# A change to a kernel

A Trainium2 kernel in raw Bass for eight cores. Each change is traced through the code before it is run; then its result is given, and at the end why.

## The inputs

From the reference program:

~~~python
kernel_name = 'mk_macaron_d1_jaxref_1024_153f2c'
def setup_inputs(seed: int = 0):
    np.random.seed(seed)
    _w = jnp.asarray
    def _L0_attn_setup():
        import jax, jax.numpy as jnp
        import numpy as np
        B, S, D = (4, 4096, 1024)
        C = 8.0
        key = jax.random.key(seed)
        k_x, k_wa, k_wx, k_ba, k_bx, k_lam = jax.random.split(key, 6)
        x = jax.random.normal(k_x, (B, S, D), dtype=jnp.float32)
        std = 1.0 / np.sqrt(D)
        Wa = jax.random.normal(k_wa, (D, D), dtype=jnp.float32) * std
        Wx = jax.random.normal(k_wx, (D, D), dtype=jnp.float32) * std
        ba = jax.random.normal(k_ba, (D,), dtype=jnp.float32) * 0.02
        bx = jax.random.normal(k_bx, (D,), dtype=jnp.float32) * 0.02
        u = jax.random.uniform(k_lam, (D,), dtype=jnp.float32, minval=0.9, maxval=0.999)
        Lam = -jnp.log(jnp.power(u, -1.0 / C) - 1.0)
        return {'x': x, 'Wa': Wa, 'Wx': Wx, 'ba': ba, 'bx': bx, 'Lam': Lam}
    _L0_attn_in = _L0_attn_setup()
    def _L0_ffn_setup():
        import jax, jax.numpy as jnp
        import numpy as np
        EPS = 1e-05
        def rmsnorm(x):
            return x * jax.lax.rsqrt(jnp.mean(x * x, axis=-1, keepdims=True) + EPS)
        def act_quant(x):
            scale = 127.0 / jnp.clip(jnp.max(jnp.abs(x), axis=-1, keepdims=True), 1e-05)
            q = jnp.clip(jnp.round(x * scale), -128.0, 127.0) / scale
            return x + jax.lax.stop_gradient(q - x)
        def weight_quant(w):
            scale = 1.0 / jnp.clip(jnp.mean(jnp.abs(w)), 1e-05)
            q = jnp.clip(jnp.round(w * scale), -1.0, 1.0) / scale
            return w + jax.lax.stop_gradient(q - w)
        def bitlinear(x, w, b):
            xq = act_quant(rmsnorm(x))
            wq = weight_quant(w)
            return jnp.einsum('bsd,fd->bsf', xq, wq) + b
        key = jax.random.key(seed)
        k0, k1, k2 = jax.random.split(key, 3)
        B, S, D, F = (2, 8192, 1024, 4096)
        x = jax.random.normal(k0, (B, S, D), dtype=jnp.float32)
        w1 = jax.random.normal(k1, (F, D), dtype=jnp.float32) * (1.0 / np.sqrt(D))
        b1 = jnp.zeros((F,), dtype=jnp.float32)
        w2 = jax.random.normal(k2, (D, F), dtype=jnp.float32) * (1.0 / np.sqrt(F))
        b2 = jnp.zeros((D,), dtype=jnp.float32)
        return {'x': x, 'w1': w1, 'b1': b1, 'w2': w2, 'b2': b2}
    _L0_ffn_in = _L0_ffn_setup()
    _d = {
        "L0_attn_x": _L0_attn_in["x"],
        "L0_attn_Wa": _L0_attn_in["Wa"],
        "L0_attn_Wx": _L0_attn_in["Wx"],
        "L0_attn_ba": _L0_attn_in["ba"],
        "L0_attn_bx": _L0_attn_in["bx"],
        "L0_attn_Lam": _L0_attn_in["Lam"],
        "L0_ffn_w1": _L0_ffn_in["w1"],
        "L0_ffn_b1": _L0_ffn_in["b1"],
        "L0_ffn_w2": _L0_ffn_in["w2"],
        "L0_ffn_b2": _L0_ffn_in["b2"],
    }
    _x0 = _d["L0_attn_x"]
    _d["L0_attn_x"] = jax.random.normal(jax.random.fold_in(jax.random.key(seed), 1), (16, 4096, 1024), dtype=_x0.dtype)
    del _x0
    return _d
~~~

## The kernel

This version passes the check below. Parts that the changes do not touch are left out, as marked.

~~~python
import numpy as np
import ml_dtypes
from contextlib import ExitStack
import concourse.bass as bass
import concourse.mybir as mybir
from concourse.bass_utils import run_bass_kernel_spmd
F32 = mybir.dt.float32
BF16 = mybir.dt.bfloat16
F16 = mybir.dt.float16
F8 = mybir.dt.float8e4
I8 = mybir.dt.int8
AF = mybir.ActivationFunctionType
ALU = mybir.AluOpType
AX = mybir.AxisListType
D = 1024
F = 4096
NCORES = 8
EPS = 1e-5
C_GRIF = 8.0
ENGINES = ("sync", "tensor", "vector", "scalar", "gpsimd")
class Sched:
    DONE = {"tensor": "sT", "vector": "sV", "scalar": "sS", "gpsimd": "sG"}
    def __init__(self, nc, semnames):
        self.nc = nc
        self.sems = {}
        self.count = {n: 0 for n in semnames}
        self.semnames = semnames
        self.q = {e: [] for e in ENGINES}
        self.entry = {}
    def make_sems(self, stack):
        for n in self.semnames:
            self.sems[n] = stack.enter_context(self.nc.semaphore(n))
    def fence(self, toks):
        self.entry = {e: list(toks) for e in ENGINES}
    def queue(self, eng, fn, sem, n, waits):
        waits = [w for w in list(waits) + self.entry.pop(eng, []) if w is not None]
        for s, v in waits:
            if v > self.count[s]:
                raise AssertionError(f"wait on future {s}: {v} > {self.count[s]}")
        self.q[eng].append((tuple(waits), fn, sem, n))
        self.count[sem] += n
        return (sem, self.count[sem])
    def put(self, eng, fn, waits=()):
        return self.queue(eng, fn, self.DONE[eng], 1, waits)
    def dma(self, sem, dst, src, waits=()):
        return self.queue("sync", lambda q: q.dma_start(dst, src), sem, 16, waits)
    def tok(self, sem):
        return (sem, self.count[sem])
    def flush(self, block):
# ... lines 50 to 53 left out
            def body(engine, ops=ops):
                passed = {}
                for waits, fn, sem, n in ops:
                    for s, v in waits:
                        if passed.get(s, 0) >= v:
                            continue
                        engine.wait_ge(self.sems[s], v)
                        passed[s] = v
                    fn(engine).then_inc(self.sems[sem], n)
            getattr(block, eng)(body)
        self.q = {e: [] for e in ENGINES}
def build_program(B_core=2, S_seq=4096):
    NTOK = B_core * S_seq
    GPERSEQ = S_seq // 128
    nc = bass.Bass("TRN2", target_bir_lowering=False)
    x_in = nc.dram_tensor("L0_attn_x", [B_core, S_seq, D], F32, kind="ExternalInput").ap()
    wa_in = nc.dram_tensor("L0_attn_Wa", [D, D], F32, kind="ExternalInput").ap()
    wx_in = nc.dram_tensor("L0_attn_Wx", [D, D], F32, kind="ExternalInput").ap()
    ba_in = nc.dram_tensor("L0_attn_ba", [D], F32, kind="ExternalInput").ap()
    bx_in = nc.dram_tensor("L0_attn_bx", [D], F32, kind="ExternalInput").ap()
    lam_in = nc.dram_tensor("L0_attn_Lam", [D], F32, kind="ExternalInput").ap()
    w1_in = nc.dram_tensor("L0_ffn_w1", [F, D], F32, kind="ExternalInput").ap()
    b1_in = nc.dram_tensor("L0_ffn_b1", [F], F32, kind="ExternalInput").ap()
    w2_in = nc.dram_tensor("L0_ffn_w2", [D, F], F32, kind="ExternalInput").ap()
    b2_in = nc.dram_tensor("L0_ffn_b2", [D], F32, kind="ExternalInput").ap()
    id_f_in = nc.dram_tensor("ident_f32", [128, 128], F32, kind="ExternalInput").ap()
    nc.dram_tensor("ident_f16", [128, 128], F16, kind="ExternalInput")
    id_b_in = nc.dram_tensor("ident_bf16", [128, 128], BF16, kind="ExternalInput").ap()
    y_out = nc.dram_tensor("y", [B_core, S_seq, D], F32, kind="ExternalOutput").ap()
    xs1 = nc.dram_tensor("xs1", [B_core, S_seq, D], F32, kind="Internal").ap()
    xs2 = nc.dram_tensor("xs2", [B_core, S_seq, D], F32, kind="Internal").ap()
    wg = nc.dram_tensor("wg", [8, 128, 2 * D], BF16, kind="Internal").ap()
    sch = Sched(nc, ["sC", "sW", "sLA", "sLB", "sOA", "sOB", "sGL", "sGO", "sWA", "sWB", "sWC",
                     "sT", "sV", "sS", "sG"]
                + [f"sR{i}" for i in range(34)] + [f"sH{i}" for i in range(6)])
    put, dma = sch.put, sch.dma
    def gtile(g):
        return g // GPERSEQ, (g % GPERSEQ) * 128
    with ExitStack() as top:
        sch.make_sems(top)
        sb = lambda name, shape, dt=F32: top.enter_context(nc.sbuf_tensor(name, shape, dt))
        w1T = sb("w1T", [128, 8 * F], F8)
        w2T = sb("w2T", [128, 32 * D], F8)
        ident_f = sb("ident_f", [128, 128])
        ident_b = sb("ident_b", [128, 128], BF16)
        nhalf = sb("nhalf", [128, 1])
        coef_h = sb("coef_h", [128, 8])
        ba_h = sb("ba_h", [128, 8])
        bx_h = sb("bx_h", [128, 8])
        carry = sb("carry", [128, 8])
        wM1 = sb("wM1", [128, 1])
        wM2h = sb("wM2h", [128, 1])
        sw1 = sb("sw1", [128, 1])
        sw2 = sb("sw2", [128, 1])
        def weights(early):
            NB = 26
            with ExitStack() as ph:
                psb = lambda n, shape, dt=F32: ph.enter_context(
                    nc.sbuf_tensor("p0" + n, shape, dt))
                ring = [psb(f"_ring{i}", [128, 1024]) for i in range(NB)]
                junk = psb("_junk", [128, 1024], BF16)
                t8 = [psb(f"_t8{i}", [128, 1024], I8) for i in range(4)]
                ones = psb("_ones", [128, 128])
                sums = psb("_sums", [128, 64])
                tot = psb("_tot", [128, 4])
                vec8 = [psb(f"_vec{i}", [8, 128]) for i in range(3)]
                pq = [ph.enter_context(nc.psum_tensor(f"p0_q{i}", [128, 1024], BF16))
                      for i in range(4)]
                pc = ph.enter_context(nc.psum_tensor("p0_c", [128, 512], F32))
                buf = [r[:] for r in ring]
                buf += [w2T[:, i * 4096:(i + 1) * 4096].bitcast(F32) for i in range(8)]
                put("vector", lambda v: v.memset(nhalf[:], -0.5))
                t_ones = put("vector", lambda v: v.memset(ones[:], 1.0))
                slot_free = [None] * len(buf)
                slot_load = [None] * len(buf)
                issued = [0]
                st = {}
                def load_to(i, src):
                    slot_load[i] = dma(f"sR{i}", buf[i], src, [slot_free[i], slot_load[i]])
                    return i, slot_load[i]
                def fetch(src):
                    i = issued[0] % NB
                    issued[0] += 1
                    return load_to(i, src) + (issued[0],)
                def abs_sum(i, ld, n):
                    if n % 2 == 0:
                        t = put("scalar", lambda s: s.activation(
                            junk[:], buf[i], AF.Abs, accum_out=sums[:, n:n + 1]),
                            waits=[ld, st.get("junk")])
                        st["junk"] = t
                    else:
                        t = put("vector", lambda v: v.tensor_reduce(
                            sums[:, n:n + 1], buf[i], axis=AX.X, op=ALU.add,
                            apply_absolute_value=True), waits=[ld])
                    slot_free[i] = t
                    st["sum" + t[0]] = t
                def mean(n0, sw, wm, deq, c):
                    a = put("vector", lambda v: v.reduce_sum(
                        tot[:, c:c + 1], sums[:, n0:n0 + 32], axis=AX.X),
                        waits=[st["sumsS"], st["sumsV"]])
                    a = put("tensor", lambda t: t.matmul(
                        pc[:, c:c + 1], ones[:], tot[:, c:c + 1], start=True, stop=True),
                        waits=[a, t_ones])
                    a = put("vector", lambda v: v.tensor_scalar(
                        tot[:, c + 2:c + 3], pc[:, c:c + 1], 1.0 / (F * D), EPS,
                        op0=ALU.mult, op1=ALU.max), waits=[a])
                    st["pc"] = a
                    t_s = put("vector", lambda v: v.reciprocal(sw[:], tot[:, c + 2:c + 3]),
                              waits=[a])
                    put("vector", lambda v: v.tensor_single_scalar(
                        wm[:], tot[:, c + 2:c + 3], deq, op=ALU.mult), waits=[a])
                    return t_s
                def ternary(i, ld, sw, t_s, n, dst, on_vector):
                    b = n % 4
                    t_q = put("vector", lambda v: v.tensor_single_scalar(
                        t8[b][:], buf[i], sw[:], op=ALU.mult),
                        waits=[ld, t_s, st.get("tmm%d" % b)])
                    slot_free[i] = t_q
                    words = t8[b][:].bitcast(BF16)
                    for k in range(4):
                        t_m = put("tensor", lambda t, k=k: t.transpose(
                            pq[b][:, k * 128:(k + 1) * 128],
                            words[:, k * 128:(k + 1) * 128], ident_b[:]),
                            waits=[t_q, t_c, st.get("tev%d" % b)] if k == 0 else [])
                    st["tmm%d" % b] = t_m
                    src = pq[b][:, 0:512].bitcast(I8).rearrange("p (k c i) -> p k i c", k=4, i=2)
                    out = dst.rearrange("p (k i) c -> p k i c", i=2)
                    if on_vector:
                        t_e = put("vector", lambda v: v.tensor_scalar(
                            out, src, 1.0, -1.0, op0=ALU.min, op1=ALU.max,
                            saturate=False), waits=[t_m])
                    else:
                        t_e = put("scalar", lambda s: s.activation(
                            out, src, AF.Sign, saturate=False), waits=[t_m])
                    st["tev%d" % b] = t_e
                w1r = w1T[:].rearrange("p (k f) -> p k f", k=8)
                w2r = w2T[:].rearrange("p (k d) -> p k d", k=32)
                def rows1(c):
                    return w1_in[c * 128:(c + 1) * 128, :]
                def rows2(c):
                    d, f = c // 4 * 128, c % 4 * 1024
                    return w2_in[d:d + 128, f:f + 1024]
                def dst1(c):
                    return w1r[:, :, c * 128:(c + 1) * 128]
                def dst2(c):
                    db, fq = c // 4, c % 4
                    return w2r[:, fq * 8:(fq + 1) * 8, db * 128:(db + 1) * 128]
                held = {}
                for c in range(32):
                    held[c] = load_to(NB + c, rows1(c)) if c < 8 else fetch(rows1(c))[:2]
                    abs_sum(*held[c], c)
                dma("sC", ident_f[:], id_f_in)
                dma("sC", ident_b[:], id_b_in)
                for i, vin in enumerate((lam_in, ba_in, bx_in)):
                    dma("sC", vec8[i][:], vin.rearrange("(c p) -> c p", p=128))
                t_c = sch.tok("sC")
                t_s1 = mean(0, sw1, wM1, 1.0 / 127.0, 0)
                n = 0
                held2 = {}
                for c in list(range(8, 32)) + list(range(8)):
                    ternary(*held[c], sw1, t_s1, n, dst1(c), n % 8 == 7)
                    held2[n] = fetch(rows2(n))
                    abs_sum(*held2[n][:2], 32 + n)
                    n += 1
                for i, (dst, mul) in enumerate(((coef_h, 1.0), (ba_h, 0.5), (bx_h, 0.5))):
                    t_v = put("tensor", lambda t, i=i: t.transpose(
                        pc[:, 8 + i * 8:16 + i * 8], vec8[i][:], ident_f[0:8, 0:8]),
                        waits=[t_c, st["pc"]])
                    t_v = put("vector", lambda v, i=i, dst=dst, mul=mul:
                              v.tensor_single_scalar(dst[:], pc[:, 8 + i * 8:16 + i * 8],
                                                     mul, op=ALU.mult), waits=[t_v])
                    st["pc"] = t_v
                    if i == 0:
                        t_l = t_v
                t_l = put("scalar", lambda s: s.activation(
                    coef_h[:], coef_h[:], AF.Exp, scale=-1.0), waits=[t_l])
                t_l = put("scalar", lambda s: s.activation(
                    coef_h[:], coef_h[:], AF.Ln, bias=1.0), waits=[t_l])
                put("vector", lambda v: v.tensor_single_scalar(
                    coef_h[:], coef_h[:], -0.5 * C_GRIF, op=ALU.mult), waits=[t_l])
                early()
                t_s2 = mean(32, sw2, wM2h, 0.5 / 127.0, 1)
                late = [c for c in range(32) if issued[0] - held2[c][2] < NB]
                again = [c for c in range(32) if c not in late]
                for c in late:
                    ternary(*held2[c][:2], sw2, t_s2, n, dst2(c), n % 3 == 2)
                    n += 1
                    if again:
                        e = again.pop(0)
                        held2[e] = fetch(rows2(e))
                        late.append(e)
            return [sch.tok(s) for s in ("sT", "sV", "sS")]
        def plan():
            n_tiles = NTOK // 128
            n1 = n3 = 0
            slots = []
            while n3 < n_tiles:
                i = len(slots)
                due = n1 < n_tiles and 1 + 3 * (n1 // 2) - (n1 % 2 == 0) <= i
                if not due and n3 < n_tiles and i >= 5 + 3 * (n3 // 2) + 6 and n3 < n1:
                    slots.append((3, n3))
                    n3 += 1
                elif n1 < n_tiles:
                    slots.append((1, n1))
                    n1 += 1
                else:
                    slots.append(None)
            return slots
        def stream_phase():
            NX = 4
            NW = 3
            TW = 256
            NG = NTOK // TW
            PERSEQ = S_seq // TW
            slots = plan()
            tiles = [s for s in slots if s is not None]
            tile_at = {}
            for j, s in enumerate(slots):
                if s is not None:
                    tile_at[j] = len(tile_at)
            with ExitStack() as ph:
                psb = lambda n, shape, dt=F32: ph.enter_context(nc.sbuf_tensor(n, shape, dt))
                b2c = psb("f_b2c", [128, D])
                xb = [psb(f"f_xb{i}", [128, D]) for i in range(NX)]
                xc = psb("f_xc", [128, D])
                q1 = psb("f_q1", [128, D], I8)
                q1T = [psb(f"f_q1T{i}", [128, D], F16) for i in range(2)]
                bnb = psb("f_bnb", [128, 12])
                cols = [psb(f"f_col{i}", [128, 32]) for i in range(3)]
                aux = [ph.enter_context(nc.psum_tensor(f"aux{i}", [128, 512], F32))
                       for i in range(2)]
                with nc.Block("stream") as blk:
                    T = [dict() for _ in tiles]
                    G = [dict() for _ in range(NG)]
# ... lines 288 to 293 left out
                    def tile(j):
                        return tile_at.get(j)
                    def before(n, k):
                        return T[n - k] if n >= k else {}
                    def next_aux():
                        i = aux_n[0] % 2
                        aux_n[0] += 1
                        return i
                    def col(n, i, w=1):
                        return cols[n % 3][:, i:i + w]
                    MEAN, VAR, MX1, S1, VV, KK, C1, GM, MX2, S2, SQ, MS, RS, C2 = (
                        0, 1, 2, 3, 4, 5, 6, 8, 12, 13, 14, 16, 17, 18)
                    def load(n):
                        kind, m = tiles[n]
                        waits = [before(n, NX).get("stored"), before(n, 2).get("load")]
                        if kind == 3:
                            waits.append(G[m // 2]["stored"])
                        b, r = gtile(m)
                        T[n]["load"] = dma("sLA" if n % 2 == 0 else "sLB", xb[n % NX][:],
                                           (x_in if kind == 1 else xs2)[b, r:r + 128, :], waits)
                    def stats(n):
                        tj = T[n]
                        x = xb[n % NX]
                        prev3 = before(n, 3)
                        put("vector", lambda v: v.bn_stats(bnb[:, 0:6], x[:, 0:512]),
                            waits=[tj["load"], before(n, 1).get("mv")])
                        a = put("vector", lambda v: v.bn_stats(bnb[:, 6:12], x[:, 512:1024]))
                        mv = put("vector", lambda v: v.bn_aggr(col(n, MEAN, 2), bnb[:]),
                                 waits=[a, prev3.get("out"), prev3.get("c2"), prev3.get("q2")])
                        tj["mv"] = mv
                        tj["xc"] = put("vector", lambda v: v.tensor_single_scalar(
                            xc[:], x[:], col(n, MEAN), op=ALU.subtract),
                            waits=[mv, before(n, 1).get("q1")])
                        tj["xb2"] = put("gpsimd", lambda g: g.tensor_tensor(
                            x[:], x[:], b2c[:], op=ALU.add), waits=tok_b2 + [tj["xc"]])
                    def quant1(n):
                        tj = T[n]
                        mx = put("vector", lambda v: v.reduce_max(
                            col(n, MX1), xc[:], axis=AX.X, apply_absolute_value=True),
                            waits=[tj["xc"]])
                        a = put("vector", lambda v: v.tensor_scalar(
                            col(n, S1), col(n, MX1), 1e-10, 1.0 / 127.0,
                            op0=ALU.max, op1=ALU.mult), waits=[mx])
                        s1 = put("vector", lambda v: v.reciprocal(col(n, S1), col(n, S1)),
                                 waits=[a])
                        tj["q1"] = put("scalar", lambda s: s.activation(
                            q1[:], xc[:], AF.Copy, scale=col(n, S1)),
                            waits=[s1, before(n, 1).get("t1")])
                        a = put("gpsimd", lambda g: g.tensor_scalar(
                            col(n, VV), col(n, VAR), 1.0 + EPS, EPS * EPS,
                            op0=ALU.mult, op1=ALU.add), waits=[tj["mv"]])
                        a = put("gpsimd", lambda g: g.tensor_tensor(
                            col(n, KK), col(n, VV), nhalf[:], op=ALU.pow), waits=[a])
                        a = put("gpsimd", lambda g: g.tensor_scalar(
                            col(n, C1), col(n, MX1), col(n, KK), EPS,
                            op0=ALU.mult, op1=ALU.max), waits=[a, mx])
                        tj["c1"] = put("gpsimd", lambda g: g.tensor_tensor(
                            col(n, C1), col(n, C1), wM1[:], op=ALU.mult), waits=[a])
                    def transp(src, blocks, dst, waits_pe, waits_act):
                        i = next_aux()
                        words = src.bitcast(BF16)
                        out = aux[i][:].bitcast(BF16)
                        for c in range(blocks):
                            a = put("tensor", lambda t, c=c: t.transpose(
                                out[:, c * 128:(c + 1) * 128],
                                words[:, c * 128:(c + 1) * 128], ident_b[:]),
                                waits=(waits_pe + aux_free[i]) if c == 0 else [])
                        pair = out[:, 0:blocks * 128].bitcast(I8).rearrange(
                            "p (c t i) -> p c i t", t=128, i=2)
# ... lines 363 to 367 left out
                    def t1(n):
                        T[n]["t1"], T[n]["q1T"] = transp(
                            q1[:], 4, q1T[n % 2][:], [T[n]["q1"]], [before(n, 2).get("mm1")])
                    def mm1(n, p):
                        tj = T[n]
                        i = p % 2
# ... lines 374 to 382 left out
                        tj["mm1"] = a
                    def evict1(n, p):
                        tj = T[n]
                        prev = before(n, 1)
                        i = p % 2
                        sl = slice(p * 1024, (p + 1) * 1024)
                        ev = put("vector", lambda v: v.scalar_tensor_tensor(
                            hg[:, sl], pm[i][:], col(n, C1), b1c[:, sl],
                            op0=ALU.mult, op1=ALU.add),
                            waits=[tj["mm1"], tj["c1"], prev.get("q2"), prev.get("sq"), tok_b1])
                        pm_free[i] = ev
                        tj["gelu%d" % p] = put("scalar", lambda s: s.activation(
                            hg[:, sl], hg[:, sl], AF.Gelu), waits=[ev])
                    def gmax(n, p):
                        sl = slice(p * 1024, (p + 1) * 1024)
                        T[n]["gm"] = put("vector", lambda v: v.reduce_max(
                            col(n, GM + p), hg[:, sl], axis=AX.X, apply_absolute_value=True),
                            waits=[T[n]["gelu%d" % p]])
                    def square(n, hf):
                        tj = T[n]
                        sl = slice(hf * 2048, (hf + 1) * 2048)
                        tj["sq"] = put("scalar", lambda s: s.activation(
                            sqj[:], hg[:, sl], AF.Square, accum_out=col(n, SQ + hf)),
                            waits=[tj["gelu%d" % (2 * hf + 1)], tj.get("sq"),
                                   before(n, 1).get("sq")])
                    def scale2(n):
                        tj = T[n]
                        mx = put("vector", lambda v: v.reduce_max(
                            col(n, MX2), col(n, GM, 4), axis=AX.X), waits=[tj["gm"]])
                        a = put("vector", lambda v: v.tensor_scalar(
                            col(n, S2), col(n, MX2), 1e-5 * EPS ** 0.5, 1.0 / 127.0,
                            op0=ALU.max, op1=ALU.mult), waits=[mx])
                        tj["s2"] = put("vector", lambda v: v.reciprocal(
                            col(n, S2), col(n, S2)), waits=[a])
                        tj["mx2"] = mx
                    def quant2(n, p):
                        sl = slice(p * 1024, (p + 1) * 1024)
                        T[n]["q2"] = put("vector", lambda v: v.tensor_single_scalar(
                            q2[:, sl], hg[:, sl], col(n, S2), op=ALU.mult),
                            waits=[T[n]["s2"], before(n, 1).get("t2")])
                    def scale2b(n):
                        tj = T[n]
                        a = put("gpsimd", lambda g: g.tensor_tensor(
                            col(n, MS), col(n, SQ), col(n, SQ + 1), op=ALU.add),
                            waits=[tj["sq"]])
                        a = put("gpsimd", lambda g: g.tensor_scalar(
                            col(n, MS), col(n, MS), 1.0 / F, EPS, op0=ALU.mult, op1=ALU.add),
# ... lines 430 to 432 left out
                        a = put("gpsimd", lambda g: g.tensor_scalar(
                            col(n, C2), col(n, MX2), col(n, RS), EPS,
                            op0=ALU.mult, op1=ALU.max), waits=[a, tj["mx2"]])
                        tj["c2"] = put("gpsimd", lambda g: g.tensor_tensor(
                            col(n, C2), col(n, C2), wM2h[:], op=ALU.mult), waits=[a])
                    def t2(n, g):
                        T[n]["t2"], T[n]["q2T%d" % g] = transp(
                            q2[:, g * 2048:(g + 1) * 2048], 8,
                            q2T[:, g * 2048:(g + 1) * 2048],
                            [T[n]["q2"]], [before(n, 1).get("mm2")])
# ... lines 443 to 469 left out
                            done1[m] = tj["stored"]
                    gate_prep = {}
                    def g_before(t):
                        return G[t - 1] if t >= 1 else gate_prep
                    def gate_fetch(u):
                        src, c = (wa_in, wx_in)[u // 8], u % 8
                        gate_prep["load%d" % u] = dma(
                            "sH%d" % (u % 6), raw[u % 6], src[c * 128:(c + 1) * 128, :],
                            [gate_prep.get("load%d" % (u - 6)), gate_prep.get("cast%d" % (u - 6))])
                    def gate_piece(u):
                        i = next_aux()
                        h = u % 2
                        a = put("vector", lambda v: v.tensor_copy(half16[h], raw[u % 6]),
                                waits=[gate_prep["load%d" % u], gate_prep.get("tr%d" % (u - 2))])
                        gate_prep["cast%d" % u] = a
                        out = aux[i][:].bitcast(BF16)
                        for k in range(8):
                            b = put("tensor", lambda t, k=k: t.transpose(
                                out[:, k * 128:(k + 1) * 128],
                                half16[h][:, k * 128:(k + 1) * 128], ident_b[:]),
                                waits=[a] + aux_free[i] if k == 0 else [])
                        gate_prep["tr%d" % u] = b
                        e = put("scalar", lambda s: s.copy(staged[h], out),
                                waits=[b, gate_prep.get("wg%d" % (u - 2))])
                        aux_free[i] = [e]
                        gate_prep["wg%d" % u] = dma(
                            "sWA" if h == 0 else "sWB",
                            wg[u % 8, :, u // 8 * D:(u // 8 + 1) * D], staged[h],
                            [e, gate_prep.get("wg%d" % (u - 2))])
                        gate_prep["scan0"] = gate_prep["scan1"] = a
                        gate_prep["gates"] = b
                        if u + 6 < 16:
                            gate_fetch(u + 6)
                    def g_rows(ap, t):
                        b, r = gtile(2 * t)
                        return ap[b, r:r + TW, :].rearrange("(m p) d -> p m d", p=128)
                    def g_load(t):
                        waits = [done1[2 * t], done1[2 * t + 1], g_before(t).get("load")]
                        if t >= 2:
                            waits.append(G[t - 2]["stored"])
                        G[t]["load"] = dma("sGL", xg[t % 2][:].rearrange("p (m d) -> p m d", m=2),
                                           g_rows(xs1, t), waits)
                    wg_load = [None] * NW
                    wg_free = [None] * NW
                    def g_weights(t, c):
                        i = (8 * t + c) % NW
                        wg_load[i] = dma(("sWA", "sWB", "sWC")[i], gw[i][:], wg[c],
                                         [wg_free[i], wg_load[i], gate_prep["wg14"],
                                          gate_prep["wg15"]])
                    def g_stats(t, m):
# ... lines 520 to 522 left out
                        put("vector", lambda v: v.bn_stats(gbn[:, o:o + 6], x[:, 0:512]),
                            waits=[G[t]["load"], g_before(t).get("mv%d" % m)])
                        a = put("vector", lambda v: v.bn_stats(gbn[:, o + 6:o + 12],
                                                               x[:, 512:1024]))
# ... lines 527 to 533 left out
                    def g_norm(t, m):
                        x = xg[t % 2][:, m * D:(m + 1) * D]
                        cl = gcol[m]
                        last = G[t].get("tin0") if m == 1 else g_before(t).get("tin1")
                        G[t]["xn%d" % m] = put("vector", lambda v: v.tensor_scalar(
                            xn[:], x, cl[:, 0:1], cl[:, 3:4],
                            op0=ALU.subtract, op1=ALU.mult),
                            waits=[G[t]["rs%d" % m], last])
                    def g_tr_in(t, m, h):
                        i = next_aux()
                        for c in range(4):
                            k = h * 4 + c
                            a = put("tensor", lambda q, c=c, k=k: q.transpose(
                                aux[i][:, c * 128:(c + 1) * 128],
                                xn[:, k * 128:(k + 1) * 128], ident_f[:]),
                                waits=[G[t]["xn%d" % m]] + aux_free[i] if c == 0 else [])
                        G[t]["tin%d" % m] = a
                        src = aux[i][:].rearrange("p (k w) -> p k w", k=4)
# ... lines 552 to 588 left out
                    def half(h):
                        return slice(h * 4 * TW, (h + 1) * 4 * TW)
                    def g_decay(t, h):
                        for c in range(4 * h, 4 * h + 4):
                            sl = slice(c * TW, (c + 1) * TW)
                            a = put("scalar", lambda s, sl=sl, c=c: s.activation(
                                ar[:, sl], ar[:, sl], AF.Exp, scale=coef_h[:, c:c + 1],
                                bias=coef_h[:, c:c + 1]), waits=[G[t]["bi%d" % h]])
                        G[t]["a%d" % h] = a
                    def g_root(t, h):
                        last = G[t].get("b0") if h == 1 else g_before(t).get("b1")
                        a = put("scalar", lambda s: s.activation(
                            sq[:], ar[:, half(h)], AF.Square),
                            waits=[G[t]["a%d" % h], last, gate_prep["wg14"], gate_prep["wg15"]])
                        G[t]["s%d" % h] = put("scalar", lambda s: s.activation(
                            sq[:], sq[:], AF.Sqrt, scale=-0.25, bias=0.25), waits=[a])
                    def g_gated(t, h):
                        G[t]["p%d" % h] = put("vector", lambda v: v.scalar_tensor_tensor(
                            bi[:, half(h)], bi[:, half(h)], 1.0, xnT[:, half(h)],
                            op0=ALU.add, op1=ALU.mult),
                            waits=[G[t]["bi%d" % h], G[t]["xnT%d" % h]])
# ... lines 610 to 626 left out
                    def g_tr_out(t, m, h):
                        i = next_aux()
                        for c in range(4):
                            o = (h * 4 + c) * TW + m * 128
                            a = put("tensor", lambda q, c=c, o=o: q.transpose(
                                aux[i][:, c * 128:(c + 1) * 128],
                                xnT[:, o:o + 128], ident_f[:]),
                                waits=[G[t]["scan%d" % h]] + aux_free[i] if c == 0 else [])
                        G[t]["tout%d" % h] = a
                        o = m * D + h * 512
                        x = xg[t % 2]
                        e = put("vector", lambda v: v.tensor_tensor(
                            x[:, o:o + 512], aux[i][:], x[:, o:o + 512], op=ALU.add),
                            waits=[a, G[t]["xn%d" % m]])
                        aux_free[i] = [e]
                        G[t]["added"] = e
                    def g_store(t):
                        G[t]["stored"] = dma("sGO", g_rows(xs2, t),
                                             xg[t % 2][:].rearrange("p (m d) -> p m d", m=2),
                                             [G[t]["added"], g_before(t).get("stored")])
                    def recur(j, at):
                        if j < 4 and at >= 0:
                            gate_piece(4 * j + at)
                        if j == 4 and at == 0:
                            for c in range(NW):
                                g_weights(0, c)
                        if j < 2:
                            return
                        t, stage = (j - 5) // 3, (j - 5) % 3
                        live = 0 <= t < NG
                        if stage == 0:
                            if at == -1 and 1 <= t <= NG:
                                g_tr_out(t - 1, 0, 1)
                                g_tr_out(t - 1, 1, 1)
                                g_store(t - 1)
                            if live and at == 0:
                                g_tr_in(t, 0, 0)
                            if live and at == 1:
                                g_tr_in(t, 0, 1)
                                g_norm(t, 1)
                            if live and at == 2:
                                g_tr_in(t, 1, 0)
                            if live and at == 3:
                                g_tr_in(t, 1, 1)
                            if at == 3 and t + 1 < NG:
                                g_load(t + 1)
                        elif stage == 1:
                            if live and at >= 0:
                                for c in ((0, 1, 2), (3, 4, 5), (6, 7), ())[at]:
                                    g_gate(t, c)
                            if live and at == 1:
                                g_gated(t, 0)
                                g_decay(t, 0)
                                g_root(t, 0)
                            if at in (0, 1) and t + 1 < NG:
                                g_stats(t + 1, at)
                            if at == 2 and t + 1 < NG:
                                g_norm(t + 1, 0)
                            if live and at == 2:
                                g_scan(t, 0)
                        elif live:
                            if at == -1:
                                g_decay(t, 1)
                                g_gated(t, 1)
                            if at == 0:
                                g_root(t, 1)
                            if at == 1:
                                g_scan(t, 1)
                            if at == 2:
                                g_tr_out(t, 0, 0)
                                g_tr_out(t, 1, 0)
                    def ahead(j):
                        if tile(j) is not None:
                            load(tile(j))
                    def early():
                        ahead(0)
                        ahead(1)
                        dma("sC", b2c[:], bass.AP(b2_in.tensor, 0, [[0, 128], [1, D]]))
                        tok_b2.append(put("gpsimd", lambda g: g.tensor_single_scalar(
                            b2c[:], b2c[:], 0.5, op=ALU.mult), waits=[sch.tok("sC")]))
                        stats(0)
                        quant1(0)
                        t1(0)
                    sch.fence(weights(early))
                    b1c = psb("f_b1c", [128, F])
                    hg = psb("f_h", [128, F])
                    sqj = psb("f_sqj", [128, 2048], BF16)
                    q2 = psb("f_q2", [128, F], I8)
                    q2T = psb("f_q2T", [128, F], F16)
                    xg = [psb(f"g_xg{i}", [128, 2 * D]) for i in range(2)]
                    xn = psb("g_xn", [128, D])
                    xnT = psb("g_xnT", [128, 8 * TW])
                    xnB = psb("g_xnB", [128, 8 * TW], BF16)
                    ar = psb("g_ar", [128, 8 * TW])
# ... lines 721 to 724 left out
                    gcol = [psb(f"g_col{i}", [128, 8]) for i in range(2)]
                    pm = [ph.enter_context(nc.psum_tensor(f"f_pm{i}", [128, 1024], F32))
                          for i in range(2)]
                    po = ph.enter_context(nc.psum_tensor("f_po", [128, 1024], F32))
                    xnT_r = xnT[:].rearrange("p (k w) -> p k w", k=8)
                    xnB_r = xnB[:].rearrange("p (k w) -> p k w", k=8)
                    raw = [r[:, i * D:(i + 1) * D] for r in (xnT, ar, bi) for i in range(2)]
                    half16 = [xnB[:, i * D:(i + 1) * D] for i in range(2)]
                    staged = [sq[:].bitcast(BF16)[:, i * D:(i + 1) * D] for i in range(2)]
                    dma("sC", b1c[:], bass.AP(b1_in.tensor, 0, [[0, 128], [1, F]]))
                    tok_b1 = sch.tok("sC")
                    for u in range(len(raw)):
                        gate_fetch(u)
                    for j in range(len(slots) + 1):
                        cur, nxt, pre = tile(j), tile(j + 1), tile(j - 1)
                        ahead(j + 2)
                        if cur is not None:
                            mm1(cur, 0)
                            evict1(cur, 0)
                        if nxt is not None:
# ... lines 745 to 790 left out
        with nc.Block("fin") as blk:
            @blk.sync
            def _(q):
                for s in ("sOA", "sOB", "sGO"):
                    q.wait_ge(sch.sems[s], sch.count[s])
                q.nop()
    return nc
_NC_CACHE = {}
def _get_nc(B_core, S_seq):
    key = (B_core, S_seq)
    if key not in _NC_CACHE:
        _NC_CACHE[key] = build_program(B_core, S_seq)
    return _NC_CACHE[key]
def kernel(L0_attn_x, L0_attn_Wa, L0_attn_Wx, L0_attn_ba, L0_attn_bx, L0_attn_Lam,
           L0_ffn_w1, L0_ffn_b1, L0_ffn_w2, L0_ffn_b2):
    x = np.ascontiguousarray(np.asarray(L0_attn_x, dtype=np.float32))
    B, S, _ = x.shape
# ... lines 808 to 832 left out
~~~

## The check

Each version is built for the chip and then run in the instruction-level simulator with its race detector on. The run must end, and the outputs must be finite and agree with the reference within bounds. A version can fail by a data race, a semaphore race, a deadlock, NaN or inf, wrong values, a read of memory that it has not written, or a refusal by the build. The simulator fills memory that was never written with NaN and refuses most reads of bytes that still belong to an earlier tile.

## Change 1, to the kernel above

~~~diff
--- before.py
+++ after.py
@@ -85,7 +85,7 @@
     wg = nc.dram_tensor("wg", [8, 128, 2 * D], BF16, kind="Internal").ap()
     sch = Sched(nc, ["sC", "sW", "sLA", "sLB", "sOA", "sOB", "sGL", "sGO", "sWA", "sWB", "sWC",
                      "sT", "sV", "sS", "sG"]
-                + [f"sR{i}" for i in range(34)] + [f"sH{i}" for i in range(6)])
+                + [f"sR{i}" for i in range(32)] + [f"sH{i}" for i in range(6)])
     put, dma = sch.put, sch.dma
     def gtile(g):
         return g // GPERSEQ, (g % GPERSEQ) * 128
@@ -105,8 +105,9 @@
         wM2h = sb("wM2h", [128, 1])
         sw1 = sb("sw1", [128, 1])
         sw2 = sb("sw2", [128, 1])
-        def weights(early):
-            NB = 26
+        def weights(spare, begin, early):
+            NB = 22
+            LAG = 6
             with ExitStack() as ph:
                 psb = lambda n, shape, dt=F32: ph.enter_context(
                     nc.sbuf_tensor("p0" + n, shape, dt))
@@ -122,6 +123,7 @@
                 pc = ph.enter_context(nc.psum_tensor("p0_c", [128, 512], F32))
                 buf = [r[:] for r in ring]
                 buf += [w2T[:, i * 4096:(i + 1) * 4096].bitcast(F32) for i in range(8)]
+                buf += spare
                 put("vector", lambda v: v.memset(nhalf[:], -0.5))
                 t_ones = put("vector", lambda v: v.memset(ones[:], 1.0))
                 slot_free = [None] * len(buf)
@@ -163,7 +165,7 @@
                     put("vector", lambda v: v.tensor_single_scalar(
                         wm[:], tot[:, c + 2:c + 3], deq, op=ALU.mult), waits=[a])
                     return t_s
-                def ternary(i, ld, sw, t_s, n, dst, on_vector):
+                def rounded(i, ld, sw, t_s, n):
                     b = n % 4
                     t_q = put("vector", lambda v: v.tensor_single_scalar(
                         t8[b][:], buf[i], sw[:], op=ALU.mult),
@@ -176,15 +178,17 @@
                             words[:, k * 128:(k + 1) * 128], ident_b[:]),
                             waits=[t_q, t_c, st.get("tev%d" % b)] if k == 0 else [])
                     st["tmm%d" % b] = t_m
+                def clipped(n, dst, on_vector):
+                    b = n % 4
                     src = pq[b][:, 0:512].bitcast(I8).rearrange("p (k c i) -> p k i c", k=4, i=2)
                     out = dst.rearrange("p (k i) c -> p k i c", i=2)
                     if on_vector:
                         t_e = put("vector", lambda v: v.tensor_scalar(
                             out, src, 1.0, -1.0, op0=ALU.min, op1=ALU.max,
-                            saturate=False), waits=[t_m])
+                            saturate=False), waits=[st["tmm%d" % b]])
                     else:
                         t_e = put("scalar", lambda s: s.activation(
-                            out, src, AF.Sign, saturate=False), waits=[t_m])
+                            out, src, AF.Sign, saturate=False), waits=[st["tmm%d" % b]])
                     st["tev%d" % b] = t_e
                 w1r = w1T[:].rearrange("p (k f) -> p k f", k=8)
                 w2r = w2T[:].rearrange("p (k d) -> p k d", k=32)
@@ -200,7 +204,7 @@
                     return w2r[:, fq * 8:(fq + 1) * 8, db * 128:(db + 1) * 128]
                 held = {}
                 for c in range(32):
-                    held[c] = load_to(NB + c, rows1(c)) if c < 8 else fetch(rows1(c))[:2]
+                    held[c] = load_to(NB + c, rows1(c)) if c < 10 else fetch(rows1(c))[:2]
                     abs_sum(*held[c], c)
                 dma("sC", ident_f[:], id_f_in)
                 dma("sC", ident_b[:], id_b_in)
@@ -208,13 +212,18 @@
                     dma("sC", vec8[i][:], vin.rearrange("(c p) -> c p", p=128))
                 t_c = sch.tok("sC")
                 t_s1 = mean(0, sw1, wM1, 1.0 / 127.0, 0)
-                n = 0
                 held2 = {}
-                for c in list(range(8, 32)) + list(range(8)):
-                    ternary(*held[c], sw1, t_s1, n, dst1(c), n % 8 == 7)
-                    held2[n] = fetch(rows2(n))
-                    abs_sum(*held2[n][:2], 32 + n)
-                    n += 1
+                order1 = list(range(10, 32)) + list(range(10))
+                for n in range(32 + LAG):
+                    if n < 32:
+                        rounded(*held[order1[n]], sw1, t_s1, n)
+                        held2[n] = fetch(rows2(n))
+                    if n == 2:
+                        begin()
+                    if 2 <= n < 34:
+                        clipped(n - 2, dst1(order1[n - 2]), n % 8 == 7)
+                    if n >= LAG:
+                        abs_sum(*held2[n - LAG][:2], 32 + n - LAG)
                 for i, (dst, mul) in enumerate(((coef_h, 1.0), (ba_h, 0.5), (bx_h, 0.5))):
                     t_v = put("tensor", lambda t, i=i: t.transpose(
                         pc[:, 8 + i * 8:16 + i * 8], vec8[i][:], ident_f[0:8, 0:8]),
@@ -233,15 +242,16 @@
                     coef_h[:], coef_h[:], -0.5 * C_GRIF, op=ALU.mult), waits=[t_l])
                 early()
                 t_s2 = mean(32, sw2, wM2h, 0.5 / 127.0, 1)
-                late = [c for c in range(32) if issued[0] - held2[c][2] < NB]
-                again = [c for c in range(32) if c not in late]
-                for c in late:
-                    ternary(*held2[c][:2], sw2, t_s2, n, dst2(c), n % 3 == 2)
-                    n += 1
-                    if again:
-                        e = again.pop(0)
-                        held2[e] = fetch(rows2(e))
-                        late.append(e)
+                order2 = [c for c in range(32) if issued[0] - held2[c][2] < NB]
+                again = [c for c in range(32) if c not in order2]
+                order2 += again
+                for n in range(32 + 2):
+                    if n < 32:
+                        rounded(*held2[order2[n]][:2], sw2, t_s2, 32 + n)
+                    if n >= 2:
+                        clipped(30 + n, dst2(order2[n - 2]), n % 4 == 3)
+                    if n < len(again):
+                        held2[again[n]] = fetch(rows2(again[n]))
             return [sch.tok(s) for s in ("sT", "sV", "sS")]
         def plan():
             n_tiles = NTOK // 128
@@ -273,6 +283,7 @@
                     tile_at[j] = len(tile_at)
             with ExitStack() as ph:
                 psb = lambda n, shape, dt=F32: ph.enter_context(nc.sbuf_tensor(n, shape, dt))
+                b1c = psb("f_b1c", [128, F])
                 b2c = psb("f_b2c", [128, D])
                 xb = [psb(f"f_xb{i}", [128, D]) for i in range(NX)]
                 xc = psb("f_xc", [128, D])
@@ -389,7 +400,7 @@
                         ev = put("vector", lambda v: v.scalar_tensor_tensor(
                             hg[:, sl], pm[i][:], col(n, C1), b1c[:, sl],
                             op0=ALU.mult, op1=ALU.add),
-                            waits=[tj["mm1"], tj["c1"], prev.get("q2"), prev.get("sq"), tok_b1])
+                            waits=[tj["mm1"], tj["c1"], prev.get("q2"), prev.get("sq")] + tok_b2)
                         pm_free[i] = ev
                         tj["gelu%d" % p] = put("scalar", lambda s: s.activation(
                             hg[:, sl], hg[:, sl], AF.Gelu), waits=[ev])
@@ -476,12 +487,16 @@
                         gate_prep["load%d" % u] = dma(
                             "sH%d" % (u % 6), raw[u % 6], src[c * 128:(c + 1) * 128, :],
                             [gate_prep.get("load%d" % (u - 6)), gate_prep.get("cast%d" % (u - 6))])
+                    def gate_cast(u):
+                        if u < 16:
+                            gate_prep["cast%d" % u] = put("vector", lambda v: v.tensor_copy(
+                                half16[u % 2], raw[u % 6]),
+                                waits=[gate_prep["load%d" % u], gate_prep.get("tr%d" % (u - 2))])
                     def gate_piece(u):
+                        gate_cast(u + 1)
                         i = next_aux()
                         h = u % 2
-                        a = put("vector", lambda v: v.tensor_copy(half16[h], raw[u % 6]),
-                                waits=[gate_prep["load%d" % u], gate_prep.get("tr%d" % (u - 2))])
-                        gate_prep["cast%d" % u] = a
+                        a = gate_prep["cast%d" % u]
                         out = aux[i][:].bitcast(BF16)
                         for k in range(8):
                             b = put("tensor", lambda t, k=k: t.transpose(
@@ -645,9 +660,11 @@
                                              xg[t % 2][:].rearrange("p (m d) -> p m d", m=2),
                                              [G[t]["added"], g_before(t).get("stored")])
                     def recur(j, at):
-                        if j < 4 and at >= 0:
-                            gate_piece(4 * j + at)
-                        if j == 4 and at == 0:
+                        if j == 1 and at == -1:
+                            gate_cast(0)
+                        if 1 <= j < 5 and at >= 0:
+                            gate_piece(4 * (j - 1) + at)
+                        if j == 5 and at == 0:
                             for c in range(NW):
                                 g_weights(0, c)
                         if j < 2:
@@ -698,17 +715,18 @@
                     def ahead(j):
                         if tile(j) is not None:
                             load(tile(j))
-                    def early():
+                    def begin():
                         ahead(0)
                         ahead(1)
-                        dma("sC", b2c[:], bass.AP(b2_in.tensor, 0, [[0, 128], [1, D]]))
+                        dma("sW", b1c[:], bass.AP(b1_in.tensor, 0, [[0, 128], [1, F]]))
+                        dma("sW", b2c[:], bass.AP(b2_in.tensor, 0, [[0, 128], [1, D]]))
+                    def early():
                         tok_b2.append(put("gpsimd", lambda g: g.tensor_single_scalar(
-                            b2c[:], b2c[:], 0.5, op=ALU.mult), waits=[sch.tok("sC")]))
+                            b2c[:], b2c[:], 0.5, op=ALU.mult), waits=[sch.tok("sW")]))
                         stats(0)
                         quant1(0)
                         t1(0)
-                    sch.fence(weights(early))
-                    b1c = psb("f_b1c", [128, F])
+                    sch.fence(weights([xb[2][:], xb[3][:]], begin, early))
                     hg = psb("f_h", [128, F])
                     sqj = psb("f_sqj", [128, 2048], BF16)
                     q2 = psb("f_q2", [128, F], I8)
@@ -731,8 +749,6 @@
                     raw = [r[:, i * D:(i + 1) * D] for r in (xnT, ar, bi) for i in range(2)]
                     half16 = [xnB[:, i * D:(i + 1) * D] for i in range(2)]
                     staged = [sq[:].bitcast(BF16)[:, i * D:(i + 1) * D] for i in range(2)]
-                    dma("sC", b1c[:], bass.AP(b1_in.tensor, 0, [[0, 128], [1, F]]))
-                    tok_b1 = sch.tok("sC")
                     for u in range(len(raw)):
                         gate_fetch(u)
                     for j in range(len(slots) + 1):
~~~

### Trace

1. The hunks, in order.
 - `sR` semaphores go from 34 to 32.
 - `weights(spare, begin, early)`: `NB` 26 to 22, new `LAG = 6`, `buf += spare`.
 - `ternary` becomes `rounded` (scale, transposes) and `clipped` (PSUM to `w1T`/`w2T`).
 - First loop: ten slots beyond the ring instead of eight, `order1`, `clipped` two trips late, `abs_sum` six late, `begin()` at n = 2.
 - Second loop: `order2`, `again`, `clipped` two late.
 - `b1c` is allocated before the weights; `evict1` waits `tok_b2` instead of `tok_b1`.
 - `gate_cast` leaves `gate_piece` and runs one piece ahead.
 - `recur` moves the gate pieces to j = 1..4 and the first `g_weights` to j = 5.
 - `begin` holds the first x loads and both bias loads, on `sW`; the spares are `xb[2]`, `xb[3]`.

2. Slots and space. `buf` holds 22 + 8 + 2 = 32 entries, indices 0..31, and `sR0`..`sR31` exist. `load_to(NB + c, ...)` for c < 10 uses 22..31. Each spare is [128, 1024] F32, the shape of a ring buffer. The ring loses 4 × 4096 = 16384 bytes per partition, and `b1c` adds 4096 × 4 = 16384 to the weight phase. The later phase held `b1c` already. Growth is zero in both.

3. Ring reuse, first loop. Rows 10..31 take fetches 0..21, slots 0..21. Can a fetch overwrite data not yet read?
 - n = 0: `rounded` reads c = 10 in slot 0 and sets `slot_free[0] = t_q`; the fetch has `issued` 22, slot 0, and waits on it.
 - n = 21: c = 31, slot 21, same pairing.
 - n = 22: `rounded` reads slot 22, while the fetch has `issued` 44, slot 0, which holds rows2(0). Its `abs_sum` was queued at n = 6, so `slot_free[0]` is that token.
 - n = 31: slot 9 holds rows2(9), summed at n = 15.
 The delayed sum always comes 16 trips before the overwrite. A row read by ScalarE in the first sum is safe too: `t_q` waits `t_s1`, and `mean` waits both `sumsS` and `sumsV`.

4. Are all sums in before the second mean? The loop runs n = 0..37, and `abs_sum` covers indices 0..31 with columns 32..63. `mean(32, ...)` follows and takes the latest tokens of both engines. Columns complete.

5. Second loop. `held2[c][2]` is 23 + c for the first fetches and `issued[0]` is 54. The test 31 - c < 22 keeps c = 10..31, and `again` is 0..9. At n = 0 `rounded` reads c = 10, slot 32 % 22 = 10; the following fetch has `issued` 54, slot 10, and waits that `t_q`. At n = 9 the slot is 19 for both. `order2[22]` is 0, whose `held2` was replaced at n = 0. The last, n = 31, reads c = 9. Every row is present once.

6. PSUM rotation. Does `clipped` take the right token and bank? At trip n it handles n - 2; `rounded` has since used banks (n - 1) % 4 and n % 4 only, so `tmm` of (n - 2) % 4 is still the wanted one. `rounded(n)` waits `tev` of n - 4, queued at trip n - 2. At the seam, `rounded(32)` needs `clipped(28)`, queued at n = 30; `clipped(31)` is queued at n = 33. In the second loop `clipped(30 + n)` pairs with `rounded(32 + (n - 2))`. `t8[b]` waits `tmm` before its rewrite. The Trainium skill says a bank shared by two engines needs a semaphore between them; these tokens are that.

7. `dst2` writes `w2T`, where rows1(0..7) lay. Those were read by `t_q` at n = 22..29. A second-loop `clipped` waits a transpose, which waits a later `sV` value, so the reads are complete, even where the clip runs on VectorE.

8. Spares. rows1(8) and rows1(9) sit in `xb[2]`, `xb[3]` and are rounded at n = 30, 31. `begin` loads only slots 0 and 1, into `xb[0]`, `xb[1]`. The load of `xb[2]` comes from `ahead(j + 2)` at j = 0, after the `gate_fetch` calls, the first of which carries the fence on sync with the final `sV` and `sS`. Closed by `sch.fence(weights(...))`.

9. Bias loads. Two DMAs on `sW` are in flight together; can a wait be met by a part? The only visible wait is `sch.tok("sW")`, the sum after both, 32 if no left-out line uses `sW`. The skill warns that intermediate counts say nothing; here the full total is awaited. `t_c` stays on `sC` at 80, with no increments of `sC` behind it in the visible code. `b1c` readers: `evict1` waits `tok_b2`, a GpSimd instruction that itself waited both loads, so the removed `tok_b1` is covered. `tok_b2` is filled in `early`, before any `evict1`. `stats(0)` waits the load recorded by `begin`.

10. Gate casts. At j = 1, at = -1, `gate_cast(0)` reads raw[0], loaded before the loop. The `recur` call sites are left out; the printed stage code has -1 entries preceding 0 entries. `gate_piece(0)` queues cast 1; cast 2 waits tr 0, since `half16[0]` is shared. Piece u = 5 casts 6, whose load was queued by piece 0 after cast 0. Piece 9 queues load 15, needed by piece 14; piece 15 casts nothing. `gate_fetch(u + 6)` waits `cast u`.

11. The delay of one j. Pieces 0..15 fall in j = 1..4, at 0..3. At j = 2 `g_load(0)` fills `xg`; at j = 3 `g_norm(0, 0)` fills `xn`; neither aliases `raw`, `half16` or `staged`. The first writers of `xnT` and `xnB` are in `g_tr_in` at j = 5, when `scan0`, `scan1` and `gates` hold cast 15 and tr 15; its waits are partly left out. `g_weights(0, c)` at j = 5 finds `wg14`, `wg15` queued at j = 4, and precedes the gates at j = 6. `g_root` waits both before it writes `sq`.

12. Deadlock: `queue` raises on a wait on a future count, and every lookup above names a token already queued, so queue order admits no cycle.

13. Weighing. No fault is found. The riskiest new access is the post-fence load into `xb[2]`/`xb[3]`, closed by the fence; next is `b1c` without its own wait, closed through `tok_b2`. What remains is unseen: the `recur` calls and any hidden use of `sW`. The forecast is a pass.

Verdict before the run: it passes the check (chance of passing: 87 in 100).

### Result

The version passed the check. It also gave the right result on a Trainium2 chip.

## Why change 1 passed

A near version failed with a semaphore race:

~~~text
SemaphoreRace: SP (I-93) increments semaphore 100:sC from 80 to 96 and is not ordered after PE (I-1852)'s wait for it >= 80, which can be met by SP (I-77) (incremented it to 16), SP (I-78) (incremented it to 32), SP (I-79) (incremented it to 48), SP (I-80) (incremented it to 64), SP (I-81) (incremented it to 80) and also by SP (I-78) (incremented it to 32), SP (I-79) (incremented it to 48), SP (I-80) (incremented it to 64), SP (I-81) (incremented it to 80) and this update: on hardware the wait may pass after either.
~~~

From that version to this one:

~~~diff
--- before.py
+++ after.py
@@ -719,9 +719,9 @@
                         ahead(0)
                         ahead(1)
-                        dma("sC", b1c[:], bass.AP(b1_in.tensor, 0, [[0, 128], [1, F]]))
-                        dma("sC", b2c[:], bass.AP(b2_in.tensor, 0, [[0, 128], [1, D]]))
+                        dma("sW", b1c[:], bass.AP(b1_in.tensor, 0, [[0, 128], [1, F]]))
+                        dma("sW", b2c[:], bass.AP(b2_in.tensor, 0, [[0, 128], [1, D]]))
                     def early():
                         tok_b2.append(put("gpsimd", lambda g: g.tensor_single_scalar(
-                            b2c[:], b2c[:], 0.5, op=ALU.mult), waits=[sch.tok("sC")]))
+                            b2c[:], b2c[:], 0.5, op=ALU.mult), waits=[sch.tok("sW")]))
                         stats(0)
                         quant1(0)
~~~

The place most easily broken is semaphore `sC`. The five identity and vector loads raise it to 5 × 16 = 80, and the first transpose in `rounded` makes PE wait for that total through `t_c`. `begin()` now queues the bias loads at n = 2.

Before them SP has waited only on `t_q` of trips 0 to 2 and on the earlier loads into those slots. The `t_q` tokens follow `tmm%d` only from n = 4, so nothing orders a bias load after PE's wait, and SP has not waited for the five loads that the wait counts. In the near version both bias loads add to `sC`. The message names I-93's step from 80 to 96 beside I-1852's wait for 80, which that update might also help to meet.

Here the loads go on `sW`. In the printed code nothing raises `sC` after 80, and `sch.tok("sW")` waits for the full 32. The rule comes from the message. The Trainium skill gives the chip's side: two transfers in flight on one semaphore can fill a count early, while the full total means all data landed.

The earlier kernel also loaded `b2c` on `sC`, but in `early()`. By then `fetch(rows2(31))` had waited a VectorE sum queued behind `t_q` of n = 4, which itself waits a transpose past PE's wait.

The trace in hindsight. The forecast was right. Step 9 decided it: `t_c` stays at 80 with no later printed increment of `sC`, and the full `sW` total is awaited. It did not ask what a bias load on `sC` would do at n = 2, and step 13 ranked the load into `xb[2]`/`xb[3]` as riskiest instead.

Recounted: 22 + 8 + 2 = 32 slots, 16384 bytes each way, slots 0, 10 and 19, bank trips n - 2, and rows 10..31 kept. Steps 10 and 11 leave the `recur` calls and part of `g_tr_in` open, and step 9 leaves hidden uses of `sW` open. The simulator pass settles these for the checker; the chip run shows a right result.

To carry over. When a DMA is moved earlier in a raw kernel, check every wait on the semaphore it increments whose total does not count that increment: unless the issuing queue has already waited on something that follows that wait, or that follows the increments which that wait counts, the increment needs another semaphore.
